# A change to a kernel

A Trainium2 kernel in raw Bass. Each change is traced through the code before it is run; then its result is given, and at the end why.

## The inputs

The reference program's inputs, by name, type and shape:

~~~text
L0_attn_encodings: float32 [1, 4096, 256]
L0_attn_attn_W: float32 [256, 768]
L0_attn_attn_b: float32 [768]
L0_attn_out_W: float32 [256, 256]
L0_attn_out_b: float32 [256]
L0_ffn_gate_w: float32 [256, 64]
L0_ffn_shared_gate_w: float32 [256, 1]
L0_ffn_shared_gate_up_w: float32 [256, 1024]
L0_ffn_shared_down_w: float32 [512, 256]
L0_ffn_expert_gate_up_w: float32 [64, 256, 256]
L0_ffn_expert_down_w: float32 [64, 128, 256]
L0_c: float32 [1, 256]
L0_wmod: float32 [256, 1536]
L1_attn_W_qkv: float32 [16, 256, 48]
L1_attn_W_out: float32 [16, 16, 256]
L1_ffn_gate_w: float32 [12, 256]
L1_ffn_expert_bias: float32 [12]
L1_ffn_w1: float32 [8, 512, 256]
L1_ffn_w2: float32 [8, 256, 512]
L1_c: float32 [1, 256]
L1_wmod: float32 [256, 1536]
~~~

## The kernel

This version passes the check below. Parts that the changes do not touch are left out, as marked.

~~~python
import concourse.bass as bass
import numpy as np
from concourse import mybir
from contextlib import ExitStack
F32 = mybir.dt.float32
BF16 = mybir.dt.bfloat16
I32 = mybir.dt.int32
U32 = mybir.dt.uint32
ALU = mybir.AluOpType
ACT = mybir.ActivationFunctionType
AX = mybir.AxisListType
P = 128
T = 4096
D = 256
KD = D // P
NT = T // P
CH = 512
NC = T // CH
TPC = CH // P
H = 16
HS = D // H
# ... lines 22 to 29 stand in the diff
LOOK = 12
SLOTS = 2 * QUADS
RING = 3
E0, I0, CAP, TOPK = 64, 128, 128, 8
IS = 512
ROW0 = D + E0
E1, EZ, F1 = 8, 4, 512
ET = E1 + EZ
class Env:
    pass
def new_sem(nc, e, name):
    e.sems.append(e.layer.enter_context(nc.semaphore(name)))
    return e.sems[-1]
def recycle_semaphores(nc, e):
    with nc.Block() as block:
        @block.sync
        def _(sp):
            for s in e.sems:
                sp.sem_clear(s)
    e.layer.close()
    e.sems = []
def settle(eng):
# ... lines 52 to 54 left out
def setup(nc, e, a):
    with ExitStack() as ctx:
        def sb(name, shape, dt=F32):
            return ctx.enter_context(nc.sbuf_tensor(name, shape, dt))
# ... lines 59 to 68 left out
        rows = ctx.enter_context(nc.psum_tensor("rows", [P, 10, D], F32))
# ... lines 70 to 75 left out
        with nc.Block() as block:
            @block.sync
            def _(sp):
                for l, c in enumerate((a.L0_c, a.L1_c)):
# ... lines 80 to 88 left out
                for l, w in enumerate((a.L0_wmod, a.L1_wmod)):
                    sp.dma_start(wmod[:, l, :, :], w.rearrange("(k p) n -> p k n", p=P)).then_inc(wmod_loaded, 16)
                xv = a.x.rearrange("(c t p) d -> c p t d", t=TPC, p=P)
                for c in range(NC):
                    sp.dma_start(e.X[:, c * TPC:(c + 1) * TPC, :], xv[c]).then_inc(x_loaded, 16)
                sp.wait_ge(x_loaded, 16 * NC)
            @block.gpsimd
            def _(pool):
                nc.gpsimd.memset(e.ident[:, :], 0.0).then_inc(pool_step, 1)
                nc.gpsimd.memset(e.mask_k[:, :], 0.0).then_inc(pool_step, 1)
# ... lines 99 to 105 left out
                nc.gpsimd.affine_select(out=e.mask_k[:, :], in_=e.mask_k[:, :], compare_op=ALU.is_ge, fill=MASKED,
# ... lines 107 to 115 left out
                nc.gpsimd.tensor_copy(e.ident_b[:, :], e.ident[:, :]).then_inc(const_made, 1)
# ... lines 117 to 121 left out
            def _(dve):
# ... lines 123 to 133 left out
                nc.vector.tensor_scalar(e.bias_qk[:, 0:KD], e.bias_qk[:, 0:KD], HS ** -0.5, None, ALU.mult)
# ... lines 135 to 139 left out
                nc.vector.tensor_copy(e.row_sb0[:, :], rows[:, 2, :])
                nc.vector.tensor_scalar(e.row_cb0[:, :], rows[:, 3, :], 1.0, None, ALU.add)
                nc.vector.tensor_copy(e.row_sb1[:, :], rows[:, 6, :])
                nc.vector.tensor_scalar(e.row_cb1[:, :], rows[:, 7, :], 1.0, None, ALU.add)
                for src, dst in ((0, e.row_ga0), (1, e.row_gb0), (4, e.row_ga1), (5, e.row_gb1)):
                    link(nc.vector.tensor_scalar(guard[:, 1, :], rows[:, src, :], 0.0, 2.0, ALU.is_ge, ALU.mult))
                    link(nc.vector.tensor_scalar(guard[:, 1, :], guard[:, 1, :], 1.0, None, ALU.subtract))
                    link(nc.vector.tensor_tensor(guard[:, 0, :], guard[:, 1, :], rows[:, src, :], ALU.mult))
                    link(nc.vector.tensor_scalar(guard[:, 0, :], guard[:, 0, :], 0.25, None, ALU.max))
                    link(nc.vector.tensor_tensor(dst[:, :], guard[:, 0, :], guard[:, 1, :], ALU.mult))
                link(nc.vector.tensor_tensor(e.row_ga1[:, :], e.row_ga1[:, :], rows[:, 8, :], ALU.mult))
# ... lines 151 to 154 left out
            def _(pe):
# ... lines 156 to 165 left out
                for j, (l, w) in enumerate(((0, 2), (0, 5), (0, 3), (0, 4), (1, 2), (1, 5), (1, 3), (1, 4))):
                    for k in range(KD):
                        nc.tensor.matmul(rows[:, j, :], c_rep[:, l, k, :], wmod[:, l, k, w * D:(w + 1) * D],
                                         start=(k == 0), stop=(k == KD - 1))
                for k in range(KD):
                    last = nc.tensor.matmul(rows[:, 8, :], e.ones[:, :], w_out1[:, k, :], start=(k == 0), stop=(k == KD - 1))
# ... lines 172 to 195 left out
def project(nc, e, l, w_qkv, bias_v):
    with ExitStack() as ctx:
        def sb(name, shape, dt=F32):
            return ctx.enter_context(nc.sbuf_tensor(f"{name}{l}", shape, dt))
        def ps(name, shape):
            return ctx.enter_context(nc.psum_tensor(f"{name}{l}", shape, F32))
# ... lines 202 to 210 left out
        tp = ps("tp", [P, KD, CH])
        qk = ps("qk", [P, 2, CH])
        vp = ps("vp", [P, 2, TPC // 2, D])
# ... lines 214 to 221 left out
        with nc.Block() as block:
            @block.sync
            def _(sp):
                sp.dma_start(w[:, :, :, :], w_qkv.rearrange("(k p) s n -> p s k n", p=P)).then_inc(w_loaded, 16)
                if bias_v is not None:
                    sp.dma_start(bv[:, :], bias_v.to_broadcast([P, D])).then_inc(w_loaded, 16)
                def body(i):
                    for u in range(2):
                        for m in range(M):
# ... lines 231 to 235 left out
                            sp.dma_start(dst[:, g * P:(g + 1) * P, bass.ds(i * 2 * CH + u * CH, CH)].rearrange("s r t -> r s t"),
# ... lines 237 to 242 left out
            def _(dve):
                if bias_v is None:
                    nc.vector.memset(bv[:, :], 0.0).then_inc(step, 1)
                    dve.wait_ge(step, 1)
                norm_stats(nc, e, dve, l, sem("norm_step"), stats_ready, root_done, lambda t: e.X[:, t, :])
                if bias_v is not None:
                    dve.wait_ge(w_loaded, 32)
                def normalise(i, u):
                    for t in range(TPC):
                        tile = i * 2 * TPC + u * TPC + t
                        nc.vector.tensor_scalar(xn[:, u, t, :], flat(e.X[:, bass.ds(tile, 1), :]),
                                                e.mv[:, bass.ds(tile, 1), 0], e.rstd[:, bass.ds(tile, 1)],
                                                ALU.subtract, ALU.mult).then_inc(xn_ready, 1)
# ... lines 256 to 258 left out
                with dve.Fori(0, NC // 2, 1) as i:
                    for u in range(2):
                        normalise(i, u)
                        for m in range(M):
                            rests(i, u, m)
                        for q in range(TPC // 2):
                            dve.wait_ge(v_ready, i * 2 * 2 + u * 2 + q + 1)
                            for r in range(2):
                                tile = i * 2 * TPC + u * TPC + q * 2 + r
                                nc.vector.tensor_tensor(
                                    e.V[:, :, bass.ds(tile, 1), :].rearrange("p h o c -> p h (o c)"),
# ... lines 270 to 272 left out
            def _(act):
                act.wait_ge(stats_ready, 1)
                nc.scalar.activation(e.root[:, :], e.var[:, :], ACT.Sqrt).then_inc(root_done, 1)
                with act.Fori(0, NC // 2, 1) as i:
                    for u in range(2):
# ... lines 278 to 281 left out
                        for m in range(M):
                            n = i * 2 * M + u * M + m
                            act.wait_ge(qk_ready, n + 1)
                            scale = HS ** -0.5 if m < KD else 1.0
# ... lines 286 to 304 left out
            def _(pe):
                pe.wait_ge(w_loaded, 16 if bias_v is None else 32)
# ... lines 307 to 326 left out
                            for r in range(2):
                                t = q * 2 + r
                                for k in range(KD):
                                    last = nc.tensor.matmul(vp[:, q, r, :], hT[:, u, k, t * P:(t + 1) * P], w[:, 2, k, :],
                                                            start=(k == 0), stop=(k == KD - 1))
                            last.then_inc(v_ready, 1)
def chunk_plan():
    plan = []
    for h in range(2):
        for j in reversed(range(NC)):
            for u in range(j + 1):
                plan.append((h, j, u, u == 0, u == j))
    return plan
def attention(nc, e, l):
    plan = chunk_plan()
    with ExitStack() as ctx:
        def sb(name, shape, dt=F32):
            return ctx.enter_context(nc.sbuf_tensor(f"{name}_a{l}", shape, dt))
        def ps(name, shape):
            return ctx.enter_context(nc.psum_tensor(f"{name}_a{l}", shape, F32))
        def sem(name):
# ... lines 348 to 353 stand in the diff
        block_max = sb("block_max", [P, 2, TPC, NC])
        neg_max = sb("neg_max", [P, TPC])
# ... lines 356 to 363 stand in the diff
        out_ps = aux[:, CH // 2:CH // 2 + TPC * VC].rearrange("p (t c) -> p t c", t=TPC)
        loaded = [sem("loaded0"), sem("loaded1")]
        ones_set, v_staged = sem("ones_set"), sem("v_staged")
        scores_ready, exp_done, pv_done, acc_saved = sem("scores_ready"), sem("exp_done"), sem("pv_done"), sem("acc_saved")
        top_ready, top_taken = sem("top_ready"), sem("top_taken")
# ... lines 369 to 375 stand in the diff
            return (n // SLOTS) * CHUNKS + sum(1 for x in plan[:n % SLOTS] if x[4])
# ... lines 377 to 383 stand in the diff
                def load(p, head):
                    for n, (a, b) in enumerate(PAIRS):
                        sp.dma_start(q_stack[p][n * HS:(n + 1) * HS, :], e.q_heads[a, bass.ds(head, 1), :, :].rearrange("o r t -> (o r) t")
# ... lines 387 to 399 stand in the diff
            def _(pool):
                for p in range(2):
                    nc.gpsimd.memset(k_stack[p][SR:P, :], 1.0).then_inc(ones_set, 1)
                pool.wait_ge(ones_set, 2)
                nc.gpsimd.memset(v_head[:, :, :, HS:VC], 0.0).then_inc(ones_set, 1)
                pool.wait_ge(ones_set, 3)
                nc.gpsimd.memset(v_head[:, :, :, HS:HS + 1], 1.0).then_inc(ones_set, 1)
                def stage(p, head):
                    nc.gpsimd.tensor_copy(v_head[:, p, :, 0:HS], e.V[:, bass.ds(head, 1), :, :].rearrange("p o t c -> p (o t) c")
                                          ).then_inc(v_staged, 1)
                pool.wait_ge(ones_set, 4)
                stage(0, 0)
                stage(1, 1)
                with pool.Fori(0, ITERS - 1, 1) as i:
                    for p in range(2):
                        pool.wait_ge(pv_done, i * SLOTS + HEAD2 * (p + 1))
# ... lines 416 to 452 stand in the diff
                    if c:
                        pe.wait_ge(neg_rows_set, i * CHUNKS + c)
                    if outs is not None:
                        pe.wait_ge(out_taken, i * CHUNKS + outs)
                    for t in range(TPC):
                        last_mm = nc.tensor.transpose(neg_ps[SR:SR + PARTS, t * P:(t + 1) * P], neg_part[:, t, :], e.ident_b[:, :])
                    last_mm.then_inc(neg_rows_ready, 1)
                def outputs(i, c, rows):
                    pe.wait_ge(acc_saved, i * CHUNKS + c + 1)
                    pe.wait_ge(out_taken, i * CHUNKS + c)
                    pe.wait_ge(neg_rows_set, i * CHUNKS + rows)
                    for t in range(TPC):
                        last_mm = nc.tensor.matmul(out_ps[:, t, :], acc_sb[:, t * P:(t + 1) * P], e.sum4[:, :], start=True, stop=True)
# ... lines 466 to 472 stand in the diff
                            pe.wait_ge(v_staged, i * 2 + h + 1)
                    for kb in range(TPC):
                        c0 = P * kb if u == j and j else 0
                        last_mm = nc.tensor.matmul(acc[VC * kb:VC * (kb + 1), c0:CH], v_head[:, h, u * TPC + kb, :],
                                                   prob[:, n % RING, kb, c0:CH], start=first, stop=last, skip_group_check=True)
                    last_mm.then_inc(pv_done, 1)
# ... lines 479 to 502 stand in the diff
            @block.scalar
            def _(act):
                def neg_rows_out(i, c):
# ... lines 506 to 517 stand in the diff
                        act.wait_ge(out_ready, i * CHUNKS + chunks_before(n))
                    nc.scalar.activation(acc_sb[:, :], acc[:, :], ACT.Copy).then_inc(acc_saved, 1)
                for n in range(LOOK - 2):
                    if plan[n][4]:
                        neg_rows_out(0, chunks_before(n))
                with act.Fori(0, ITERS, 1) as i:
# ... lines 524 to 531 stand in the diff
                            save(i, n - 1)
                    save(i, SLOTS - 1)
# ... lines 534 to 545 stand in the diff
                    if s == 0:
                        dve.wait_ge(top_taken, i * TPC * SLOTS + TPC * (n + 1))
                        if c:
                            dve.wait_ge(neg_rows_ready, i * CHUNKS + c)
                        nc.vector.tensor_reduce(neg_part[:, :, 0], block_max[:, j % 2, :, 0:j + 1], AX.X, ALU.max, negate=True)
                        nc.vector.tensor_reduce(neg_max[:, :], block_max[:, j % 2, :, 0:j + 1], AX.X, ALU.max, negate=True).then_inc(step, 1)
                    elif s == 1:
                        dve.wait_ge(step, seen + 1)
                        nc.vector.tensor_tensor(neg_rest[:, :], neg_max[:, :], neg_part[:, :, 0], ALU.subtract).then_inc(step, 1)
                    elif s == 2:
                        dve.wait_ge(step, seen + 2)
                        nc.vector.tensor_copy(neg_part[:, :, 1], neg_rest[:, :]).then_inc(step, 1)
                    else:
                        dve.wait_ge(step, seen + 3)
                        nc.vector.tensor_tensor(neg_part[:, :, 2], neg_rest[:, :], neg_part[:, :, 1], ALU.subtract).then_inc(neg_ready, 1)
                def normalise(i, c, s):
                    h, j = chunk_of(c)
                    if s == 0:
                        dve.wait_ge(out_ready, i * CHUNKS + c + 1)
                        nc.vector.reciprocal(recip[:, :], out_ps[:, :, HS]).then_inc(recip_done, 1)
                    else:
                        dve.wait_ge(recip_done, i * CHUNKS + c + 1)
                        nc.vector.tensor_tensor(e.O[:, j * TPC:(j + 1) * TPC, bass.ds((i * 2 + h) * HS, HS)],
# ... lines 569 to 580 stand in the diff
                    for n in range(SLOTS):
                        tops_down(i, n + LOOK, chunks_before(n - 2) if n > 1 and plan[n - 2][4] else None)
                    for c in (CHUNKS - 2, CHUNKS - 1):
                        normalise(i, c, 0)
                        normalise(i, c, 1)
def project_out(nc, e):
    with ExitStack() as ctx:
        def sem(name):
            return new_sem(nc, e, f"po_{name}")
        o_in = ctx.enter_context(nc.sbuf_tensor("o_in", [P, 2, TPC, D], F32))
        oT = ctx.enter_context(nc.sbuf_tensor("oT", [P, 2, KD, CH], F32))
        tp = ctx.enter_context(nc.psum_tensor("po_tp", [P, KD, CH], F32))
        y = ctx.enter_context(nc.psum_tensor("po_y", [P, 2, TPC, D], F32))
        staged, turned, oT_ready, y_ready, added = sem("staged"), sem("turned"), sem("oT"), sem("y"), sem("added")
        with nc.Block() as block:
            @block.gpsimd
            def _(pool):
                with pool.Fori(0, NC // 2, 1) as i:
                    for u in range(2):
                        pool.wait_ge(turned, i * 2)
                        nc.gpsimd.tensor_copy(o_in[:, u, :, :], e.O[:, bass.ds(i * 2 * TPC + u * TPC, TPC), :]).then_inc(staged, 1)
            @block.tensor
# ... lines 603 to 626 left out
            def _(dve):
                with dve.Fori(0, NC // 2, 1) as i:
                    for u in range(2):
                        dve.wait_ge(y_ready, i * 2 + u + 1)
                        x = e.X[:, bass.ds(i * 2 * TPC + u * TPC, TPC), :]
                        nc.vector.tensor_tensor(x, y[:, u, :, :], x, ALU.add).then_inc(added, 1)
def feed_norm(nc, e, l, gate_w, gate_bias, outs):
    with ExitStack() as ctx:
        def sb(name, shape, dt=F32):
            return ctx.enter_context(nc.sbuf_tensor(f"fn{l}_{name}", shape, dt))
        def ps(name, shape):
            return ctx.enter_context(nc.psum_tensor(f"fn{l}_{name}", shape, F32))
# ... lines 639 to 646 left out
        tp = ps("tp", [P, KD, CH])
        lg = ps("lg", [P, TPC, 128])
        turned_sel = ps("turned_sel", [P, CH])
# ... lines 650 to 656 left out
        xn_ready, turned, hT_ready, rows_ready, lg_ready, lg_taken = sem("xn"), sem("turned"), sem("hT"), sem("rows"), sem("lg"), sem("lg_taken")
# ... lines 658 to 661 left out
        NL = 1 if gate_bias is None else 2
        with nc.Block() as block:
            @block.sync
            def _(sp):
                sp.dma_start(gw[:, :, :], gate_w.rearrange("(k p) n -> p k n", p=P)).then_inc(ld, 16)
                if gate_bias is not None:
                    sp.dma_start(gb[:, :], gate_bias).then_inc(ld, 16)
                if l == 0:
                    table = e.table.rearrange("(c t p) w -> c p t w", t=TPC, p=P)
                    with sp.Fori(0, NC // 2, 1) as i:
                        for u in range(2):
                            sp.wait_ge(rows_ready, i * 2 + u + 1)
                            sp.dma_start(table[bass.ds(i * 2 + u, 1), :, :, 0:D].rearrange("o p t w -> (o p) t w"), row_h[:, u, :, :]).then_inc(stored, 16)
                    sp.wait_ge(stored, 16 * NC)
            @block.vector
            def _(dve):
                norm_stats(nc, e, dve, l, sem("norm_step"), stats_ready, root_done, lambda t: e.X[:, t, :])
# ... lines 679 to 683 left out
                with dve.Fori(0, NC // 2, 1) as i:
                    for u in range(2):
                        dve.wait_ge(rows_ready, i * 2)
                        dve.wait_ge(turned, i * 2)
                        for t in range(TPC):
                            tile = i * 2 * TPC + u * TPC + t
                            nc.vector.tensor_scalar(xn[:, u, t, :], flat(e.X[:, bass.ds(tile, 1), :]), e.mv[:, bass.ds(tile, 1), 0],
                                                    e.rstd[:, bass.ds(tile, 1)], ALU.subtract, ALU.mult).then_inc(xn_ready, 1)
                        dve.wait_ge(lg_ready, i * 2 + u + 1)
                        logits = e.logits[:, bass.ds(i * 2 * TPC + u * TPC, TPC), :]
                        nc.vector.tensor_copy(logits, lg[:, :, 0:G]).then_inc(lg_taken, 1)
                        if l == 0:
# ... lines 696 to 703 left out
                            nc.vector.tensor_tensor(e.chosen[:, bass.ds(i * 2 * TPC + u * TPC, TPC), :], lg[:, :, 0:E0], left[:, :, :], ALU.not_equal).then_inc(scaled, 1)
                            dve.wait_ge(scaled, i * 2 + u + 1)
                            dve.wait_ge(sel_turned, i * 2)
                            nc.vector.tensor_tensor(sel[:, u, :, :], e.chosen[:, bass.ds(i * 2 * TPC + u * TPC, TPC), :],
                                                    rank[:, bass.ds(i * 2 * TPC + u * TPC, TPC)].rearrange("p (t o) -> p t o", o=1).to_broadcast([P, TPC, E0]),
                                                    ALU.mult).then_inc(sel_ready, 1)
            @block.gpsimd
            def _(pool):
                if l == 0:
                    nc.gpsimd.iota(rank_i[:, :], [[-P, NT]], base=T, channel_multiplier=-1).then_inc(rank_ready, 1)
                with pool.Fori(0, NC // 2, 1) as i:
                    for u in range(2):
# ... lines 716 to 719 left out
                        else:
                            dst = e.H[:, bass.ds(i * 2 * TPC + u * TPC, TPC), :]
# ... lines 722 to 727 left out
            def _(act):
                act.wait_ge(stats_ready, 1)
                nc.scalar.activation(e.root[:, :], e.var[:, :], ACT.Sqrt).then_inc(root_done, 1)
                with act.Fori(0, NC // 2, 1) as i:
                    for u in range(2):
                        act.wait_ge(turned, i * 2 + u + 1)
                        act.wait_ge(lg_ready, i * 2)
                        for k in range(KD):
                            nc.scalar.activation(hTc[:, u, k, :], tp[:, k, :], ACT.Identity,
                                                 bias=e.col[:, sb_ + k:sb_ + k + 1], scale=e.col[:, cb + k:cb + k + 1]).then_inc(hT_ready, 1)
                            nc.scalar.activation(e.hT[:, k, bass.ds(i * 2 * CH + u * CH, CH)], tp[:, k, :], ACT.Identity,
                                                 bias=e.col[:, sb_ + k:sb_ + k + 1], scale=e.col[:, cb + k:cb + k + 1]).then_inc(hT_ready, 1)
                        if l == 0:
                            act.wait_ge(sel_turned, i * 2 + u + 1)
                            nc.scalar.activation(e.order[E0 * u:E0 * (u + 1), bass.ds(i * CH, CH)], turned_sel[E0 * u:E0 * (u + 1), :], ACT.Copy).then_inc(order_ready, 1)
            @block.tensor
            def _(pe):
                pe.wait_ge(ld, 16 * NL)
                with pe.Fori(0, NC // 2, 1) as i:
                    for u in range(2):
# ... lines 748 to 757 left out
                        for t in range(TPC):
                            for k in range(KD):
                                last = nc.tensor.matmul(lg[:, t, 0:G], hTc[:, u, k, t * P:(t + 1) * P], gw[:, k, :],
                                                        start=(k == 0), stop=(k == KD - 1 and gate_bias is None))
                            if gate_bias is not None:
# ... lines 763 to 771 left out
def shared_expert(nc, e, a):
    with ExitStack() as ctx:
        def sb(name, shape, dt=F32):
            return ctx.enter_context(nc.sbuf_tensor(f"se_{name}", shape, dt))
        def ps(name, shape):
            return ctx.enter_context(nc.psum_tensor(f"se_{name}", shape, F32))
# ... lines 778 to 790 left out
        first = sb("first", [E0, CAP])
        slot_f = sb("slot_f", [P, 2, E0])
        shared_y = sb("shared_y", [P, 2, TPC, D])
        up = ps("up", [P, 2, 2, CH])
        y = ps("y", [P, TPC, D])
        tk = ps("tk", [P, E0])
# ... lines 797 to 800 left out
        with nc.Block() as block:
            @block.sync
            def _(sp):
# ... lines 804 to 808 left out
                with sp.Fori(0, NC, 1) as i:
                    sp.wait_ge(x_ready, i + 1)
                    sp.dma_start(xs[bass.ds(i, 1)].rearrange("o p t d -> (o p) t d"), e.X[:, bass.ds(i * TPC, TPC), :]).then_inc(stored, 16)
# ... lines 812 to 817 left out
            def _(dve):
# ... lines 819 to 825 left out
                link(nc.vector.tensor_reduce(small[:, 0, :], experts, AX.X, ALU.max))
# ... lines 827 to 829 left out
                link(nc.vector.tensor_reduce(small[:, 1, :], weight[:, :, :], AX.X, ALU.add))
# ... lines 831 to 835 left out
                with dve.Fori(0, NC // 2, 1) as i:
                    for u in range(2):
                        for f in range(FT):
# ... lines 839 to 841 left out
                            if f % 2 == 0:
# ... lines 843 to 850 left out
                                nc.vector.tensor_copy(cand[:, bass.ds(i * 2 * rounds * 8 + r * 8, 8)], eight[:, r, :]).then_inc(found, 1)
                        dve.wait_ge(y_ready, i * 2 + u + 1)
                        for t in range(TPC):
                            tile = i * 2 * TPC + u * TPC + t
                            nc.vector.scalar_tensor_tensor(shared_y[:, u, t, :], y[:, t, :], sig[:, bass.ds(tile, 1)], e.row_gb0[:, :],
                                                           ALU.mult, ALU.mult).then_inc(y_taken, 1)
                        x = e.X[:, bass.ds(i * 2 * TPC + u * TPC, TPC), :]
# ... lines 858 to 860 left out
                for r in range(CAP // 8):
                    link(nc.vector.max(first[:, r * 8:(r + 1) * 8], both[:, :, :]))
                    link(nc.vector.match_replace(both[:, :, :], first[:, r * 8:(r + 1) * 8], both[:, :, :], 0.0))
                dve.wait_ge(tk_ready, 1)
                link(nc.vector.tensor_scalar(slot_f[:, 0, :], tk[:, :], -1.0, float(T), ALU.mult, ALU.add))
                link(nc.vector.tensor_scalar(slot_f[:, 1, :], slot_f[:, 0, :], float(T - 1), None, ALU.min))
# ... lines 867 to 869 left out
            def _(act):
                act.wait_ge(softmax_in, 1)
                nc.scalar.activation(weight[:, :, :], weight[:, :, :], ACT.Exp).then_inc(softmax_ex, 1)
# ... lines 873 to 881 left out
            def _(pe):
                pe.wait_ge(ld, 32)
                with pe.Fori(0, NC // 2, 1) as i:
                    for u in range(2):
                        for f in range(FT):
                            m = u * FT + f
                            pe.wait_ge(a_ready, i * 2 * FT + max(m - 1, 0))
                            for s in range(2):
                                for k in range(KD):
                                    last = nc.tensor.matmul(up[:, m % 2, s, :], wu[:, k, s * IS + f * P:s * IS + (f + 1) * P],
                                                            e.hT[:, k, bass.ds(i * 2 * CH + u * CH, CH)], start=(k == 0), stop=(k == KD - 1))
# ... lines 893 to 900 left out
                nc.tensor.transpose(tk[:, :], first[:, :], e.ident[0:E0, 0:E0]).then_inc(tk_ready, 1)
def routed_experts(nc, e, a):
    R = 4
    with ExitStack() as ctx:
        def sb(name, shape, dt=F32):
            return ctx.enter_context(nc.sbuf_tensor(f"re_{name}", shape, dt))
        def ps(name, shape):
            return ctx.enter_context(nc.psum_tensor(f"re_{name}", shape, F32))
# ... lines 909 to 912 left out
        rows = sb("rows", [P, R, ROW0])
# ... lines 914 to 920 left out
        tp = ps("tp", [P, 2, KD, CAP])
        up = ps("up", [P, 2, 2 * I0])
        ta = ps("ta", [P, 2, CAP])
        y = ps("y", [P, 2, D])
# ... lines 925 to 929 left out
        with nc.Block() as block:
            @block.sync
            def _(sp):
                with sp.Fori(0, E0 // R, 1) as i:
                    for r in range(R):
                        sp.wait_ge(y_ready, i * R)
                        sp.dma_start(wu[:, r, :, :], a.L0_up[bass.ds(i * R + r, 1)].rearrange("o (k p) n -> p (o k) n", p=P)).then_inc(w_loaded[r], 16)
                        sp.dma_start(wd[:, r, :], a.L0_down[bass.ds(i * R + r, 1)].rearrange("o p n -> (o p) n")).then_inc(w_loaded[r], 16)
            @block.gpsimd
            def _(pool):
                with pool.Fori(0, E0 // R, 1) as i:
                    for r in range(R):
                        nc.gpsimd.tensor_copy(at[:, r, 0:1], e.from_token[:, bass.ds(i * R + r, 1)]).then_inc(at_ready, 1)
                        pool.wait_ge(at_ready, i * 2 * R + 2 * r + 1)
                        nc.gpsimd.tensor_copy(at[:, r, 1:2], e.to_token[:, bass.ds(i * R + r, 1)]).then_inc(at_ready, 1)
                        pool.wait_ge(at_ready, i * 2 * R + 2 * r + 2)
                        settle(pool)
                        pool.indirect_dma_start(out=rows[:, r, :], out_offset=None, in_=e.table,
                                                in_offset=bass.IndirectOffsetOnAxis(ap=at[:, r, 0:1], axis=0)).then_inc(gathered[r], 16)
                    for r in range(R):
# ... lines 950 to 952 left out
                        pool.indirect_dma_start(out=e.x_dram, out_offset=bass.IndirectOffsetOnAxis(ap=at[:, r, 1:2], axis=0),
                                                in_=add[:, r, :], in_offset=None, bounds_check=T - 1, oob_is_err=False,
# ... lines 955 to 957 left out
            def _(pe):
                def turn(i, r):
                    pe.wait_ge(gathered[r], i * 16 + 16)
                    pe.wait_ge(rT_ready, i * R + max(r - 1, 0))
                    for k in range(KD):
                        last = nc.tensor.transpose(tp[:, r % 2, k, :], rows[:, r, k * P:(k + 1) * P], e.ident[:, :])
# ... lines 964 to 990 left out
            def _(dve):
                with dve.Fori(0, E0 // R, 1) as i:
                    for r in range(R):
                        dve.wait_ge(gathered[r], i * 16 + 16)
                        nc.vector.tensor_copy(w[:, r, :], rows[:, r, bass.ds(i * R + (D + r), 1)]).then_inc(w_ready, 1)
# ... lines 996 to 1001 left out
def reload_x(nc, e, by_sixteen):
    with nc.semaphore("reloaded%d" % by_sixteen) as reloaded, nc.Block() as block:
        @block.sync
        def _(sp):
            if by_sixteen:
                xv = e.x_dram.rearrange("(g p c) d -> p g c d", p=P, c=HS)
                for g in range(NT // HS):
                    sp.dma_start(e.X[:, g * HS:(g + 1) * HS, :], xv[:, g]).then_inc(reloaded, 16)
                sp.wait_ge(reloaded, 16 * (NT // HS))
            else:
                xv = e.x_dram.rearrange("(c t p) d -> c p t d", t=TPC, p=P)
                for c in range(NC):
                    sp.dma_start(e.X[:, c * TPC:(c + 1) * TPC, :], xv[c]).then_inc(reloaded, 16)
                sp.wait_ge(reloaded, 16 * NC)
def mixed_residual(nc, e):
    with ExitStack() as ctx:
        part = ctx.enter_context(nc.sbuf_tensor("mixed", [P, 2, HS, D], F32))
        scaled = [new_sem(nc, e, f"mix_scaled{g}") for g in range(2)]
        with nc.Block() as block:
            def work(eng, ops, g):
                o = e.O[:, :, :].rearrange("p (j g) (n c) -> p g c n j", g=2, n=H)[:, g]
                for c in range(HS):
                    row = e.row_ga1[:, :].rearrange("p (n j) -> p n j", n=H)
                    ops.tensor_tensor(part[:, g, c, :].rearrange("p (n j) -> p n j", n=H), o[:, c], row, ALU.mult).then_inc(scaled[g], 1)
                eng.wait_ge(scaled[g], HS)
                x = e.X[:, g * HS:(g + 1) * HS, :]
                ops.tensor_tensor(x, x, part[:, g], ALU.add).then_inc(scaled[g], 1)
                eng.wait_ge(scaled[g], HS + 1)
# ... lines 1030 to 1035 left out
def feed_experts(nc, e, a):
    with ExitStack() as ctx:
        def sb(name, shape, dt=F32):
            return ctx.enter_context(nc.sbuf_tensor(f"fe_{name}", shape, dt))
        def ps(name, shape):
            return ctx.enter_context(nc.psum_tensor(f"fe_{name}", shape, F32))
# ... lines 1042 to 1057 left out
        hid = ps("hid", [P, FT, CH])
        y = ps("y", [P, 2, TPC, D])
        loaded = [sem("loaded0"), sem("loaded1")]
        ids_made, chain, gap_ready, share_ready, weights_ready = sem("ids"), sem("chain"), sem("gap"), sem("share"), sem("weights")
        hid_ready, a_ready, y_ready, y_taken, done, stored = sem("hid"), sem("a"), sem("y"), sem("y_taken"), sem("done"), sem("stored")
        out_v = a.out.rearrange("(g p c) d -> p g c d", p=P, c=HS)
        with nc.Block() as block:
            @block.sync
            def _(sp):
                def load(p, ex):
                    sp.dma_start(w1[:, p, :, :], a.L1_w1[bass.ds(ex, 1)].rearrange("o (k p) f -> p (o k) f", p=P)).then_inc(loaded[p], 16)
                    sp.dma_start(w2[:, p, :, :], a.L1_w2[bass.ds(ex, 1)].rearrange("o (k p) d -> p (o k) d", p=P)).then_inc(loaded[p], 16)
# ... lines 1070 to 1075 left out
                for t in range(NT // TPC):
                    g, c = (t * TPC) // HS, (t * TPC) % HS
# ... lines 1078 to 1084 left out
            def _(dve):
# ... lines 1086 to 1111 left out
                link(nc.vector.tensor_reduce(zero[:, :], weight[:, :, E1:ET], AX.X, ALU.add))
# ... lines 1113 to 1116 left out
                with dve.Fori(0, E1 // 2, 1) as i:
                    for p in range(2):
                        for c in range(NC):
# ... lines 1120 to 1122 left out
                            for t in range(TPC):
                                acc = e.H[:, c * TPC + t, :]
                                nc.vector.scalar_tensor_tensor(acc, y[:, c % 2, t, :], weight[:, c * TPC + t, bass.ds(i * 2 + p, 1)], acc,
                                                               ALU.mult, ALU.add).then_inc(y_taken, 1)
                dve.wait_ge(y_taken, E1 * NC * TPC)
                for c in range(NC):
# ... lines 1129 to 1132 left out
                    nc.vector.tensor_tensor(acc, acc, e.X[:, c * TPC:(c + 1) * TPC, :], ALU.add).then_inc(done, 1)
# ... lines 1134 to 1147 left out
            def _(pe):
# ... lines 1149 to 1165 left out
                with pe.Fori(0, E1 // 2, 1) as i:
                    for p in range(2):
                        pe.wait_ge(loaded[p], i * 32 + 32)
# ... lines 1169 to 1173 left out
def program(nc, a, stop=99):
    e = Env()
    with ExitStack() as ctx:
# ... lines 1177 to 1179 left out
        def sb(name, shape, dt=F32):
            return ctx.enter_context(nc.sbuf_tensor(name, shape, dt))
        def dram(name, shape, dt=F32):
            return nc.dram_tensor(name, shape, dt, kind="Internal").ap()
        e.X = sb("X", [P, NT, D])
        e.ident, e.ident_b = sb("ident", [P, P]), sb("ident_b", [P, P], BF16)
        e.ones, e.sum4 = sb("ones", [P, P]), sb("sum4", [P, VC])
        e.mask_k, e.mask_q = sb("mask_k", [P, P], BF16), sb("mask_q", [P, CH + P], BF16)
# ... lines 1188 to 1193 left out
        e.q_dram, e.k_dram = dram("q_parts", (PARTS, D, T), BF16), dram("k_parts", (PARTS, D, T), BF16)
        e.table, e.x_dram = dram("table", (T, ROW0)), dram("x_after", (T, D))
        e.q_heads = e.q_dram.rearrange("s (h r) t -> s h r t", r=HS)
        e.k_heads = e.k_dram.rearrange("s (h r) t -> s h r t", r=HS)
        setup(nc, e, a)
        with ExitStack() as att:
            e.V = att.enter_context(nc.sbuf_tensor("V", [P, H, NT, HS], F32))
# ... lines 1201 to 1208 left out
        if stop == 3:
            return dump(nc, e, a, e.X)
        with ExitStack() as ffn:
            e.hT = ffn.enter_context(nc.sbuf_tensor("hT_0", [P, KD, T], F32))
            e.logits = ffn.enter_context(nc.sbuf_tensor("logits_0", [P, NT, E0 + 1], F32))
            e.chosen = ffn.enter_context(nc.sbuf_tensor("chosen", [P, NT, E0], F32))
            e.order = ffn.enter_context(nc.sbuf_tensor("order", [P, T // 2], F32))
# ... lines 1216 to 1219 left out
            if stop == 4:
                return dump(nc, e, a, e.X)
# ... lines 1222 to 1224 left out
        if stop == 5:
            return dump(nc, e, a, e.X)
        with ExitStack() as att:
            e.V = att.enter_context(nc.sbuf_tensor("V1", [P, H, NT, HS], F32))
# ... lines 1229 to 1233 left out
        if stop == 6:
            return dump(nc, e, a, e.X, True)
        with ExitStack() as ffn:
            e.hT = ffn.enter_context(nc.sbuf_tensor("hT_1", [P, KD, T], F32))
            e.H = ffn.enter_context(nc.sbuf_tensor("H_1", [P, NT, D], F32))
# ... lines 1239 to 1241 left out
def dump(nc, e, a, src, by_sixteen=False):
    with nc.semaphore("dumped") as dumped, nc.Block() as block:
        @block.sync
        def _(sp):
            if src is None:
                sp.dma_start(a.out.rearrange("(t p) (h c) -> p h t c", p=P, h=H)[:, 0], e.V[:, 0]).then_inc(dumped, 16)
            elif by_sixteen:
                for g in range(2):
                    sp.dma_start(a.out.rearrange("(g p c) d -> p g c d", p=P, c=HS)[:, g], src[:, g * HS:(g + 1) * HS, :]).then_inc(dumped, 16)
# ... lines 1251 to 1254 left out
def lay_out(x):
    def qkv_heads(w):
        return np.ascontiguousarray(w.reshape(-1, H, 3, HS).transpose(0, 2, 1, 3).reshape(-1, 3, D))
    return {
# ... lines 1259 to 1268 left out
        "L1_gate_w": np.ascontiguousarray(x["L1_ffn_gate_w"].T), "L1_bias": x["L1_ffn_expert_bias"].reshape(1, ET),
# ... lines 1270 to 1275 left out
def kernel(**inputs):
# ... lines 1277 to 1285 left out
    a.out = nc.dram_tensor("out_0", (T, D), F32, kind="ExternalOutput").ap()
    program(nc, a)
    r = _run(nc, [arrays], core_ids=[0])
    return r.results[0]["out_0"].reshape(1, T, D)
~~~

## The check

Each version is built for the chip and then run in the instruction-level simulator with its race detector on. The run must end, and the outputs must be finite and agree with the reference within bounds. A version can fail by a data race, a semaphore race, a deadlock, NaN or inf, wrong values, a read of memory that it has not written, or a refusal by the build. The simulator fills memory that was never written with NaN and refuses most reads of bytes that still belong to an earlier tile. The race detector takes semaphore waits and drains, with what follows from them, as order. Queue order serves between TensorE's matmuls and transposes, except in the row-tile case below; on another engine it does not order a compute instruction's write after an earlier compute instruction's read, whatever the distance. It also counts as data races, when nothing orders them, two engines on one PSUM bank and 32-partition quadrant, reads included; two matmuls from different row tiles of one tiling mode into one bank and quadrant; and two Pool instructions in which different Q7 cores both read or both write the same 16 partitions, the cores being counted from each operand's start partition. A wait on an engine's compute instruction covers its earlier compute instructions. Most reads of SBUF or PSUM bytes last written under another tensor's name are refused, padding included.

## Change 1, to the kernel above

~~~diff
--- before.py
+++ after.py
@@ -22,8 +22,10 @@
 EPS = 1e-5
 MASKED = -1e30
 PARTS = 3
-PAIRS = [(0, 0), (1, 0), (2, 0), (0, 1), (1, 1), (0, 2)]
+PAIRS = [(0, 0), (1, 0), (0, 1), (1, 1), (2, 0), (0, 2)]
+LEAD = 4
 SR = len(PAIRS) * HS
+LR = LEAD * HS
 MR = SR + PARTS
 VC = 32
 QUADS = NC * (NC + 1) // 2
@@ -348,6 +350,8 @@
             return new_sem(nc, e, f"at{l}_{name}")
         q_stack = [sb(f"q_stack{p}", [P, T], BF16) for p in range(2)]
         k_stack = [sb(f"k_stack{p}", [P, T], BF16) for p in range(2)]
+        q_high = [sb(f"q_high{p}", [P, T // 2], BF16) for p in range(2)]
+        k_high = [sb(f"k_high{p}", [P, T], BF16) for p in range(2)]
         v_head = sb("v_head", [P, 2, NT, VC])
         prob = sb("prob", [P, RING, TPC, CH])
         acc_sb = sb("acc_sb", [P, CH])
@@ -356,8 +360,8 @@
         neg_rest = sb("neg_rest", [P, TPC])
         neg_part = sb("neg_part", [P, TPC, PARTS], BF16)
         recip = sb("recip", [P, TPC])
-        scores = ps("scores", [P, 2, 2, CH])
-        tops = ps("tops", [P, 2, CH])
+        scores = ps("scores", [P, 3, CH])
+        tops = ps("tops", [P, 3, CH])
         acc = ps("acc", [P, CH])
         aux = ps("aux", [P, CH])
         neg_ps = aux[:, 0:CH // 2].bitcast(BF16)
@@ -369,7 +373,8 @@
         neg_ready, neg_rows_ready, neg_rows_set = sem("neg_ready"), sem("neg_rows_ready"), sem("neg_rows_set")
         out_ready, out_taken = sem("out_ready"), sem("out_taken")
         recip_done, step = sem("recip_done"), sem("step")
-        LOADS = 2 * len(PAIRS) * 16
+        LOADS = 2 * (len(PAIRS) + LEAD) * 16
+        TILE_ORDER = (0, 2, 1, 3)
         ITERS = H // 2
         CHUNKS = 2 * NC
         def chunks_before(n):
@@ -377,7 +382,7 @@
         def chunk_of(c):
             return (c // NC) % 2, NC - 1 - c % NC
         HEAD2 = QUADS
-        assert SLOTS % RING == 0 and not any(plan[LOOK - d][4] for d in (1, 2, 3))
+        assert SLOTS % RING == 0 and TPC * SLOTS % 3 == 0 and not any(plan[LOOK - d][4] for d in (1, 2, 3))
         with nc.Block() as block:
             @block.sync
             def _(sp):
@@ -387,13 +392,20 @@
                                      ).then_inc(loaded[p], 16)
                         sp.dma_start(k_stack[p][n * HS:(n + 1) * HS, :], e.k_heads[b, bass.ds(head, 1), :, :].rearrange("o r t -> (o r) t")
                                      ).then_inc(loaded[p], 16)
+                        if n < LEAD:
+                            rows = slice(P - LR + n * HS, P - LR + (n + 1) * HS)
+                            sp.dma_start(q_high[p][rows, :].rearrange("r (j t) -> r j t", j=NC),
+                                         e.q_heads[a, bass.ds(head, 1), :, :].rearrange("o r (j s t) -> (o r) j s t", j=NC, s=2)[:, :, 1, :]
+                                         ).then_inc(loaded[p], 16)
+                            sp.dma_start(k_high[p][rows, :], e.k_heads[b, bass.ds(head, 1), :, :].rearrange("o r t -> (o r) t")
+                                         ).then_inc(loaded[p], 16)
                 load(0, 0)
                 load(1, 1)
                 with sp.Fori(0, ITERS - 1, 1) as i:
                     for p in range(2):
-                        sp.wait_ge(scores_ready, i * 2 * SLOTS + 2 * (HEAD2 * (p + 1)))
+                        sp.wait_ge(scores_ready, i * TPC * SLOTS + TPC * (HEAD2 * (p + 1)))
                         load(p, i * 2 + 2 + p)
-                sp.wait_ge(scores_ready, (ITERS - 1) * 2 * SLOTS + 2 * HEAD2)
+                sp.wait_ge(scores_ready, (ITERS - 1) * TPC * SLOTS + TPC * HEAD2)
                 load(0, 0)
                 sp.wait_ge(loaded[0], LOADS * (ITERS + 1))
             @block.gpsimd
@@ -416,37 +428,42 @@
                         stage(p, i * 2 + 2 + p)
             @block.tensor
             def _(pe):
-                def main_scores(i, n, half):
+                def main_scores(i, n, blocks):
                     h, j, u, first, last = plan[n % SLOTS]
-                    if n > 0:
-                        pe.wait_ge(exp_done, i * 2 * SLOTS + 2 * n + half - 1)
-                    if half == 0 and first:
+                    if 0 in blocks and first:
                         pe.wait_ge(neg_rows_set, i * CHUNKS + chunks_before(n) + 1)
-                    for b in range(2):
-                        kb = 2 * half + b
+                    for kb in blocks:
+                        m = TPC * n + kb
+                        if m >= 3:
+                            pe.wait_ge(exp_done, i * TPC * SLOTS + m - 2)
                         diag = u == j
                         c0 = P * kb if diag and j else 0
-                        last_mm = nc.tensor.matmul(scores[:, half, b, c0:CH],
+                        last_mm = nc.tensor.matmul(scores[:, m % 3, c0:CH],
                                                    k_stack[h][0:MR, u * CH + kb * P:u * CH + (kb + 1) * P],
                                                    q_stack[h][0:MR, j * CH + c0:(j + 1) * CH], start=True, stop=not diag)
                         if diag:
                             m0 = P * kb if j else 0
-                            last_mm = nc.tensor.matmul(scores[:, half, b, m0:P * (kb + 1)], e.ident_b[:, :],
+                            last_mm = nc.tensor.matmul(scores[:, m % 3, m0:P * (kb + 1)], e.ident_b[:, :],
                                                        e.mask_q[:, CH - (P * kb - m0):CH + P], start=False, stop=True)
-                    last_mm.then_inc(scores_ready, 1)
-                def top_scores(i, n, t):
+                        last_mm.then_inc(scores_ready, 1)
+                def top_scores(i, n, pair):
                     h, j, u, first, last = plan[n % SLOTS]
-                    m = 4 * n + t
+                    m = TPC * n + 2 * pair
                     if m >= 2:
                         pe.wait_ge(top_taken, i * TPC * SLOTS + m - 1)
-                    if t == 0 and j == NC - 1 and first:
+                    if pair == 0 and j == NC - 1 and first:
                         pe.wait_ge(loaded[h], i * LOADS + (n // SLOTS + 1) * LOADS)
                     diag = u == j
-                    width = P * (t + 1) if diag else CH
-                    last_mm = nc.tensor.matmul(tops[:, m % 2, 0:width], q_stack[h][0:SR, j * CH + t * P:j * CH + (t + 1) * P],
-                                               k_stack[h][0:SR, u * CH:u * CH + width], start=True, stop=not diag)
+                    low, high = TILE_ORDER[2 * pair:2 * pair + 2]
+                    width = [P * (t + 1) if diag else CH for t in (low, high)]
+                    nc.tensor.matmul(tops[:, m % 3, 0:width[0]], q_stack[h][0:LR, j * CH + low * P:j * CH + (low + 1) * P],
+                                     k_stack[h][0:LR, u * CH:u * CH + width[0]], start=True, stop=not diag)
+                    q0 = j * (CH // 2) + (high - 2) * P
+                    last_mm = nc.tensor.matmul(tops[:, (m + 1) % 3, 0:width[1]], q_high[h][P - LR:P, q0:q0 + P],
+                                               k_high[h][P - LR:P, u * CH:u * CH + width[1]], start=True, stop=not diag)
                     if diag:
-                        last_mm = nc.tensor.matmul(tops[:, m % 2, t * P:width], e.ident_b[:, :], e.mask_k[:, :], start=False, stop=True)
+                        for b, t in enumerate((low, high)):
+                            last_mm = nc.tensor.matmul(tops[:, (m + b) % 3, t * P:width[b]], e.ident_b[:, :], e.mask_k[:, :], start=False, stop=True)
                     last_mm.then_inc(top_ready, 1)
                 def neg_rows(i, c, outs):
                     pe.wait_ge(neg_ready, i * CHUNKS + c + 1)
@@ -466,7 +483,7 @@
                     last_mm.then_inc(out_ready, 1)
                 def weigh(i, n):
                     h, j, u, first, last = plan[n]
-                    pe.wait_ge(exp_done, i * 2 * SLOTS + 2 * n + 2)
+                    pe.wait_ge(exp_done, i * TPC * SLOTS + TPC * (n + 1))
                     if first:
                         pe.wait_ge(acc_saved, i * CHUNKS + chunks_before(n))
                         if j == NC - 1:
@@ -479,24 +496,21 @@
                 pe.wait_ge(ones_set, 4)
                 pe.wait_ge(loaded[1], LOADS)
                 for n in range(LOOK):
-                    for t in range(TPC):
-                        top_scores(0, n, t)
+                    for pair in range(2):
+                        top_scores(0, n, pair)
                     if n >= 2 and plan[n - 2][4]:
                         neg_rows(0, chunks_before(n - 2), None)
-                main_scores(0, 0, 0)
-                main_scores(0, 0, 1)
+                main_scores(0, 0, (0, 1, 2, 3))
                 with pe.Fori(0, ITERS, 1) as i:
                     for n in range(SLOTS):
                         ahead = n + LOOK
-                        main_scores(i, n + 1, 0)
+                        main_scores(i, n + 1, (0, 1))
                         top_scores(i, ahead, 0)
-                        main_scores(i, n + 1, 1)
+                        main_scores(i, n + 1, (2, 3))
                         top_scores(i, ahead, 1)
-                        top_scores(i, ahead, 2)
                         if plan[(ahead - 2) % SLOTS][4]:
                             neg_rows(i, chunks_before(ahead - 2), chunks_before(max(n - 1, 0)))
                         weigh(i, n)
-                        top_scores(i, ahead, 3)
                         if n > 0 and plan[n - 1][4]:
                             outputs(i, chunks_before(n - 1), chunks_before(ahead - 1))
                     outputs(i, CHUNKS - 1, chunks_before(SLOTS + LOOK - 2))
@@ -506,12 +520,13 @@
                     act.wait_ge(neg_rows_ready, i * CHUNKS + c + 1)
                     h, j = chunk_of(c)
                     nc.scalar.activation(q_stack[h][SR:SR + PARTS, j * CH:(j + 1) * CH], neg_ps[SR:SR + PARTS, :], ACT.Copy).then_inc(neg_rows_set, 1)
-                def exps(i, n, half):
+                def exps(i, n):
                     h, j, u, first, last = plan[n % SLOTS]
-                    act.wait_ge(scores_ready, i * 2 * SLOTS + 2 * n + half + 1)
-                    c0 = 2 * P if u == j and j and half else 0
-                    nc.scalar.activation(prob[:, n % RING, 2 * half:2 * half + 2, c0:CH], scores[:, half, :, c0:CH], ACT.Exp
-                                         ).then_inc(exp_done, 1)
+                    for kb in range(TPC):
+                        m = TPC * n + kb
+                        act.wait_ge(scores_ready, i * TPC * SLOTS + m + 1)
+                        c0 = P * kb if u == j and j else 0
+                        nc.scalar.activation(prob[:, n % RING, kb, c0:CH], scores[:, m % 3, c0:CH], ACT.Exp).then_inc(exp_done, 1)
                 def save(i, n):
                     act.wait_ge(pv_done, i * SLOTS + n + 1)
                     if chunks_before(n):
@@ -524,8 +539,7 @@
                     for n in range(SLOTS):
                         if n >= RING:
                             act.wait_ge(pv_done, i * SLOTS + n - RING + 1)
-                        exps(i, n, 0)
-                        exps(i, n, 1)
+                        exps(i, n)
                         if n and plan[(n + LOOK - 3) % SLOTS][4]:
                             neg_rows_out(i, chunks_before(n + LOOK - 3))
                         if n and plan[n - 1][4]:
@@ -534,12 +548,13 @@
             @block.vector
             def _(dve):
                 CHAIN = 3
-                def top(i, n, t):
+                def top(i, n, s):
                     h, j, u, first, last = plan[n % SLOTS]
-                    m = 4 * n + t
-                    dve.wait_ge(top_ready, i * TPC * SLOTS + m + 1)
+                    m, t = TPC * n + s, TILE_ORDER[s]
+                    if s % 2 == 0:
+                        dve.wait_ge(top_ready, i * 2 * SLOTS + m // 2 + 1)
                     width = P * (t + 1) if u == j else CH
-                    nc.vector.tensor_reduce(block_max[:, j % 2, t, u:u + 1], tops[:, m % 2, 0:width], AX.X, ALU.max).then_inc(top_taken, 1)
+                    nc.vector.tensor_reduce(block_max[:, j % 2, t, u:u + 1], tops[:, m % 3, 0:width], AX.X, ALU.max).then_inc(top_taken, 1)
                 def negate(i, n, s):
                     j, c = plan[n % SLOTS][1], chunks_before(n)
                     seen = i * CHUNKS * CHAIN + CHAIN * c
@@ -569,12 +584,12 @@
                                                 out_ps[:, :, 0:HS], recip[:, :].rearrange("p (t o) -> p t o", o=1).to_broadcast([P, TPC, HS]),
                                                 ALU.mult).then_inc(out_taken, 1)
                 def tops_down(i, n, out_chunk):
-                    for t in range(TPC):
-                        top(i, n, t)
+                    for s in range(TPC):
+                        top(i, n, s)
                         if n and plan[(n - 1) % SLOTS][4]:
-                            negate(i, n - 1, t)
-                        if out_chunk is not None and t < 2:
-                            normalise(i, out_chunk, t)
+                            negate(i, n - 1, s)
+                        if out_chunk is not None and s < 2:
+                            normalise(i, out_chunk, s)
                 for n in range(LOOK):
                     tops_down(0, n, None)
                 with dve.Fori(0, ITERS, 1) as i:
~~~

### Trace

**Step 1. The hunks in order.**
- Constants: `PAIRS` is reordered, and `LEAD = 4` and `LR = 64` are added. `SR = 96` and `MR = 99` stay.
- SBUF: two `q_high` [128, 2048] BF16 and two `k_high` [128, 4096] BF16.
- PSUM: `scores` becomes [P, 3, CH] (was 4 banks) and `tops` becomes [P, 3, CH] (was 2 banks).
- `LOADS` becomes 2·(6+4)·16 = 320, `TILE_ORDER = (0, 2, 1, 3)` is added, and the assert gains `TPC * SLOTS % 3 == 0`.
- SP: extra DMAs into `q_high` and `k_high`; the `scores_ready` thresholds are scaled from 2 to 4 per slot.
- PE `main_scores`: one wait and one increment per key block, bank `m % 3`.
- PE `top_scores`: two query tiles per call, from row tiles 0 and 64, with one `top_ready` per pair.
- PE `weigh` and the loop: new thresholds and a new call order.
- ACT `exps`: four activations per slot, four `exp_done` increments.
- DVE `top` and `tops_down`: renamed index, wait on every second s.

**Step 2. Space.** PSUM holds 3 + 3 + `acc` 1 + `aux` 1 = 8 banks of 2 KiB, as before. SBUF grows by 2·4096 + 2·8192 = 24576 bytes. The large tensors visible in attention are X, V and O at 32768 each, `q_stack` and `k_stack` 32768 together, `v_head` 8192, `prob` 24576, `acc_sb` 2048, eight rows 8192, and the identities, masks and ones about 2944. With the growth that is about 201600 bytes of about 212,800. Some 11 KiB remain for the small tensors on unprinted lines, so nothing printed shows an overflow.

**Step 3. New loads.** Are the bytes read by the high matmul written? For n = 0..3, `rows` is 64..79, 80..95, 96..111 and 112..127, so partitions 64..127 are filled. `q_high` takes `[:, :, 1, :]`, the second 256 tokens of every 512 chunk. The read at `q0 = j * (CH // 2) + (high - 2) * P` with `high` 2 or 3 picks tiles 2 and 3. Every DMA adds 16 to `loaded[p]`: 6·2 + 4·2 = 20 DMAs, 320 = `LOADS`. The wait `i * LOADS + (n // SLOTS + 1) * LOADS` matches. Reload of head 0 waits for 144 `scores_ready` counts, and the tops of those slots were issued earlier still. These bytes are sound.

**Step 4. Tops, three banks.** Pair m writes banks m%3 and (m+1)%3. The second was last used by index m-2, whose reduce gives `top_taken` m-1, exactly the wait. For m=2: banks 2 and 0, wait 1. For m=4: banks 1 and 2, wait 3. The reduction m-1 may still run, in bank (m+2)%3, which the pair does not touch. Across iterations 288 % 3 = 0, so the rotation holds.

Do different row tiles meet in one bank? Bank 0 gets m=0 from row 0 and m=3 from row 64. Between them stand `top_ready`, the DVE reduce and `top_taken`. Within a pair the banks differ. The mask matmul contracts 128 rows, a different tiling mode with a single row tile. The Trainium skill, on TensorE, says that matmuls complete in program order, so the pair's last increment covers the low matmul. No conflict here. Operands start together at 0 or at 64, which is legal.

**Step 5. DVE.** `i * 2 * SLOTS + m // 2 + 1` for n=0: s=0 waits 1, s=2 waits 2; for n=71, s=2: 2·71+1+1 = 144. PE increments 144 per iteration. `negate` waits on `top_taken` at 4(n+1), four increments per slot, so `block_max` is complete before it is read. The permuted t only changes which column comes when.

**Step 6. Precision.** The tops drop (2,0) and (0,2), but they supply only the shift that both numerator and denominator share. The main scores still contract all six pairs. A tiny change of shift leaves the ratio intact.

**Step 7. Scores, ordinary trips.** Bank m%3 was last read by exp m-3, that is `exp_done` ≥ m-2, as written. Prologue: kb=3, m=3, waits 1; ACT produces it after `scores_ready` 1. ACT first does `neg_rows_out` for chunk 0, whose rows PE already issued in the LOOK loop. Fine.

Middle trip n=20: PE `main_scores(i, 21, (2, 3))`, kb=3, m=87, waits `exp_done` ≥ 85. That is the first exp of slot 21 itself, not of slot 20. ACT must therefore pass everything between `exps(20)` and `exps(21)`. The items are `neg_rows_out` for slot 29, whose rows PE issued on trip 19; `save(i, 19)` only if slot 19 ended a chunk, needing `pv_done` 20 from `weigh(19)` on trip 19; and `pv_done` ≥ 19 at the top of trip 21. All were issued by PE earlier, so it proceeds.

**Step 8. Scores, the last trip.** Does the same hold at n=71? PE issues `main_scores(i, 72, (0, 1))`: m = 288 and 289, waits 286 and 287, met inside `exps(71)`. Then `(2, 3)`: kb=2, m=290, waits `i*288 + 288`, met by the end of `exps(71)`. kb=3, m=291, waits `i*288 + 289`. That 289th increment is kb=0 of `exps(i+1, 0)`.

ACT, after `exps(i, 71)`, leaves the slot loop and executes `save(i, SLOTS - 1)`, which stands inside the `Fori` body. It begins `act.wait_ge(pv_done, i * SLOTS + n + 1)`, i.e. `i*72 + 72`. `pv_done` rises once per `weigh`, so the 72nd comes from `weigh(i, 71)`. In PE's body `weigh(i, n)` stands after `main_scores(i, n + 1, (2, 3))` and `top_scores(i, ahead, 1)`.

So PE waits for exp 289, ACT waits for `weigh(71)`, and `weigh(71)` sits behind PE's wait. Could another increment fill either count? `exp_done` is incremented only in `exps`, four per slot, 288 by then. `pv_done` is incremented only in `weigh`, 71 by then. Neither can. The old second-half wait was `2n + half`, at n=72 and half 1 equal to 145-1 = 144, all from the same iteration, so it did not reach over the `save`.

**Step 9. Remaining places.** `outputs` on trip n waits for `neg_rows_set` that ACT makes on trip n+1 after `exps(n+1)`; all four blocks of that slot are issued by then, so this adds no cycle. SP's thresholds 144·(p+1) are reached within the iteration. `weigh` waits `4(n+1)`, met by `exps(n)`.

**Step 10. Weighing.** Loads, banks, row tiles and counts close. The cycle in step 8 is present on every schedule, already at i=0 of the first attention layer, since both queues are in order. Nothing printed fails before it. The forecast is a deadlock between the tensor and scalar engines at the end of the first iteration.

Verdict before the run: it deadlocks (chance of passing: 3 in 100).

### Result

The version deadlocked.

~~~text
DeadlockException: Deadlock detected!
simulate(): machine quiescent with 10 timeline(s) still parked — deadlock:
  Core 0: PE waits for ACT, ACT waits for PE.
  The program has branches, so an instruction said to be still to come may never run.
  Core 0: PE is stuck at I-3680 (Matmult, kernel.py:441): at0_exp_done (Sem132) is 288 and must be >= 289. ACT I-3724 (Activation, kernel.py:529) adds 1 on each pass of its loop, and ACT is stuck in that loop at I-5199; 287 more instructions would add to it.
  Core 0: ACT is stuck at I-5199 (EventSemaphore, just before kernel.py:534): at0_pv_done (Sem133) is 71 and must be >= 72. PE I-1320 (Matmult, kernel.py:493) adds 1 on each pass of its loop, and PE is stuck in that loop at I-3680; 71 more instructions would add to it.
  Core 0: DVE is stuck at I-6485 (TensorReduce, kernel.py:557): at0_top_ready (Sem135) is 167 and must be >= 168. PE I-1294 (Matmult, kernel.py:462) adds 1 on each pass of its loop, and PE is stuck in that loop at I-3680; 143 more instructions would add to it.
  Core 0: PL is stuck at I-16959 (FusedRegOps, just before kernel.py:420): at0_pv_do
~~~

## Trying a fix

Step 8's cycle: the message shows PE at `at0_exp_done` 288 of 289, ACT at `at0_pv_done` 71 of 72; DVE's 167 of 168 follows. The message is cut at PL. Block 3 of slot 0 belongs at the next iteration's start, after `weigh` and both `outputs`.

~~~diff
--- before.py
+++ after.py
@@ -501,11 +501,12 @@
                     if n >= 2 and plan[n - 2][4]:
                         neg_rows(0, chunks_before(n - 2), None)
-                main_scores(0, 0, (0, 1, 2, 3))
+                main_scores(0, 0, (0, 1, 2))
                 with pe.Fori(0, ITERS, 1) as i:
+                    main_scores(i, 0, (3,))
                     for n in range(SLOTS):
                         ahead = n + LOOK
                         main_scores(i, n + 1, (0, 1))
                         top_scores(i, ahead, 0)
-                        main_scores(i, n + 1, (2, 3))
+                        main_scores(i, n + 1, (2, 3) if n < SLOTS - 1 else (2,))
                         top_scores(i, ahead, 1)
                         if plan[(ahead - 2) % SLOTS][4]:
~~~

The last trip now waits only to `exp_done` 288, so `weigh(71)` and both `outputs` release `save(71)`. The moved block waits for `i * 288 + 1`, and its bank, 3 % 3 = 291 % 3 = 0, and the increment order stay. It also removes a wait that the last iteration could never meet, having no later `exps`. The small remaining risk is a hidden race among row tiles, or a value fault that the first stop concealed. Chance of passing: 84 in 100.

The patched version passed the check.

The run confirms that the cycle is gone and that the last iteration ends; the patched version was not run on a chip. It cures the fault by moving one block; its three edits were run only together. The fix's text was wrong in one point: not both `outputs` release `save(71)`. `save` needs `weigh(71)` for `pv_done` and the `outputs` of trip 71, chunk 14, for `out_ready`; the `outputs` after the slot loop, chunk 15, itself waits for the `acc_saved` increment that `save(71)` makes. Given up is one block's look-ahead per iteration boundary: block 3 of the next slot 0 now follows `weigh(i, SLOTS - 1)` and the last `outputs`. The printed code shows no other place to mend.

## Why change 1 failed

A look-ahead wait may count only increments that the other engine can make before it needs something queued behind that wait. The rule comes from the code's waits and program order. Before the change, `2 * n + half - 1` gave 144 at n=72, half 1, all from the same iteration.

A second fault stood in the same wait. On the last iteration, i = 7, it asked for 7·288 + 289 = 2305, while 8 iterations of `exps` give 2304. No later `exps` exists, so breaking the cycle alone would have left PE stuck there. A wait must have its increment on the final iteration too, whether made inside the loop or outside it. At the head of the body, block 3 asks for `i * 288 + 1`, at most 2017, which the same iteration supplies.

A chip would hang too: the Trainium skill's page on debugging hangs names unsatisfiable semaphore waits as a cause of hangs (not run on a chip).

The trace in hindsight. Step 8 decided it, and step 10 rightly placed it in iteration 0 of the first attention. One quote in step 8 is false: "The old second-half wait was `2n + half`"; the code has `2 * n + half - 1`, whose value is the 144 that the step then gives. Step 8 also missed that at i = ITERS - 1 no `exps(i+1, 0)` exists, a second wait that could not be met; the forecast of the fix named it, and the patched version removes it. Step 2's sum rests partly on unprinted allocations such as `e.O`; the build reached simulation, so the space fitted. The bank rotation, row tiles and loads of steps 3 to 5 are kept in the patched version, which passes.

To carry over. When a software-pipelined loop's waits are made finer, compute the look-ahead wait on the last trip: if it needs an increment from the next iteration, check what the other engine must pass first, and whether the final iteration has such an increment at all.
